# A change to a kernel

A Trainium2 kernel in Tile for eight cores. Each change is traced through the code before it is run; then its result is given, and at the end why.

## The inputs

From the reference program:

~~~python
kernel_name = 'mk_conv_preact_d2_conv_nhwc64_r2_232b6f'
~~~

The reference program's inputs, by name, type and shape, before any split over the cores:

~~~text
x: bfloat16 [8, 128, 128, 32]
L0_conv_w15: bfloat16 [5, 5, 96, 32]
L0_conv_b15: bfloat16 [32]
L0_conv_w25: bfloat16 [5, 5, 32, 32]
L0_conv_b25: bfloat16 [32]
L0_conv_w13: bfloat16 [3, 3, 96, 32]
L0_conv_b13: bfloat16 [32]
L0_conv_w23: bfloat16 [3, 3, 32, 32]
L0_conv_b23: bfloat16 [32]
L0_conv_w12: bfloat16 [2, 2, 96, 32]
L0_conv_b12: bfloat16 [32]
L0_conv_w22: bfloat16 [2, 2, 32, 32]
L0_conv_b22: bfloat16 [32]
L0_conv_wd1: bfloat16 [3, 3, 32, 32]
L0_conv_bd1: bfloat16 [32]
L0_conv_wd2: bfloat16 [3, 3, 32, 32]
L0_conv_bd2: bfloat16 [32]
L0_conv_wd3: bfloat16 [3, 3, 32, 32]
L0_conv_bd3: bfloat16 [32]
L0_conv_wca: bfloat16 [1, 1, 32, 96]
L0_conv_bca: bfloat16 [96]
L0_conv_wcb: bfloat16 [3, 3, 128, 32]
L0_conv_bcb: bfloat16 [32]
L0_conv_bn_gamma: bfloat16 [32]
L0_conv_bn_beta: bfloat16 [32]
L0_conv_bn_mean: bfloat16 [32]
L0_conv_bn_var: bfloat16 [32]
L0_conv_whf: bfloat16 [1, 1, 96, 32]
L0_conv_bhf: bfloat16 [32]
L1_conv_codebook: bfloat16 [512, 32]
~~~

## The kernel

This version passes the check below.

~~~python
import numpy as np
import concourse.bass as bass
import concourse.tile as tile
from concourse import mybir
from concourse.libnrt import (
    TRN2_NUM_CORES_PER_NODE as NODE,
    PhysicalAddress,
    get_dma_mask_from_physical,
    logical_to_physical_core_id,
)
AF = mybir.ActivationFunctionType
ALU = mybir.AluOpType
AX = mybir.AxisListType
F32 = mybir.dt.float32
F16 = mybir.dt.float16
BF16 = mybir.dt.bfloat16
I32 = mybir.dt.int32
U32 = mybir.dt.uint32
U16 = mybir.dt.uint16
def input_shard_spec():
    return {"x": (("core_a", "core_b", "hbm"), None, None, None)}
def _route(logical, parity):
    me = logical_to_physical_core_id(logical, parity, trn_type="TRN2")
    root = logical_to_physical_core_id(logical - logical % 8, parity, trn_type="TRN2")
    return me, root, get_dma_mask_from_physical(me, root)
LAYOUT16 = {}
LAYOUT32 = {}
def _consts():
    p = np.arange(128)
    c = p % 32
    b = p // 32
    eye32 = (c[:, None] == c[None, :]).astype(np.float32)
    parts16 = []
    def add16(name, a):
        a = np.asarray(a, np.float32).reshape(128, -1)
        off = sum(q.shape[1] for q in parts16)
        LAYOUT16[name] = (off, a.shape[1])
        parts16.append(a)
    vl = np.zeros((128, 64))
    vh = np.zeros((128, 64))
    for h2 in range(64):
        vl[2 * h2, h2] = vl[2 * h2 + 1, h2] = 0.5
        vh[2 * h2, h2], vh[2 * h2 + 1, h2] = -0.5, 0.5
    add16("VL", vl)
    add16("VH", vh)
    add16("ID", np.eye(128))
    sgn = np.array([[1, -1, -1, 1], [1, -1, 1, -1], [1, 1, -1, -1], [1, 1, 1, 1]], np.float32)
    m1 = np.zeros((128, 128))
    for pb in range(4):
        for pos in range(4):
            for ch in range(32):
                m1[32 * pb + ch, 32 * pos + ch] = 0.5 * sgn[pos, pb]
    add16("M1", m1)
    m3 = np.zeros((128, 4, 128))
    for g in range(4):
        for pos in range(4):
            for ch in range(32):
                m3[32 * g + ch, g, 32 * pos + ch] = 0.5
    add16("M3", m3)
    sel = np.zeros((128, 2, 64))
    for pos in range(4):
        i, j = pos // 2, pos % 2
        for ch in range(32):
            sel[32 * pos + ch, i, 32 * j + ch] = 1
    add16("SEL", sel)
    ca = np.zeros((128, 128))
    ca[p % 32 == 0] = 1
    ca[p % 32 == 1] = 4096
    add16("CA", ca)
    add16("CB", np.full((128, 128), 128.0))
    add16("CC", np.full((128, 128), 1.0 / 32.0))
    add16("RB", np.full((128, 512), -3072.0))
    add16("RC", np.tile(np.where(np.arange(512) < 256, np.arange(512) / 512.0, 0.5), (128, 1)))
    k16 = np.concatenate(parts16, 1).astype(np.float16)
    parts32 = []
    def add32(name, a):
        a = np.asarray(a, np.float32).reshape(128, -1)
        off = sum(q.shape[1] for q in parts32)
        LAYOUT32[name] = (off, a.shape[1])
        parts32.append(a)
    add32("A", 0.25 * eye32)
    add32("B", 0.5 * eye32 * (b[:, None] == 0))
    add32("ONES", np.ones((128, 128)))
    add32("NHALF", np.full((128, 128), -0.5))
    add32("eps3", np.full((128, 1), 1e-3))
    add32("pm5", np.full((128, 1), -0.5))
    add32("pp5", np.full((128, 1), 0.5))
    add32("nm2", np.where(b == 0, -2.0, 0.0))
    add32("mhl", np.where(b >= 2, 1.0, 0.0))
    add32("slh", np.where(b < 2, -0.5, 0.5))
    add32("mh", np.where(c == 0, 1.0, 0.0))
    add32("mB", np.where(c == 1, 3072.0, 0.0))
    k32 = np.concatenate(parts32, 1).astype(np.float32)
    return k16, k32
def kernel(tc, ins, outs):
    nc = tc.nc
    PSUM = bass.MemoryType.PSUM
    k16, k32 = _consts()
    d16 = nc.inline_tensor(k16)
    d32 = nc.inline_tensor(k32)
    V, S, G, T = nc.vector, nc.scalar, nc.gpsimd, nc.tensor
    I = {k.replace("L0_conv_", "").replace("L1_conv_", ""): v for k, v in ins.items()}
    mm = T.matmul
    pools = []
    def pool(name, **kw):
        cm = tc.tile_pool(name=name, **kw)
        p = cm.__enter__()
        pools.append(cm)
        return p
    sp = pool("sb", bufs=1)
    dp = pool("db", bufs=2)
    def sb(name, shape, dt):
        return sp.tile(shape, dt, name=name)
    xs = sp.tile([128, 4096], BF16, tag="big0", name="xs")
    xv = I["x"][0].rearrange("h w c -> h (w c)")
    c16 = sb("c16", list(k16.shape), F16)
    c32 = sb("c32", list(k32.shape), F32)
    def K16(n):
        o, l = LAYOUT16[n]
        return c16[:, o:o + l]
    def K32(n):
        o, l = LAYOUT32[n]
        return c32[:, o:o + l]
    TB = {5: 0, 3: 25, 2: 34}
    W2B = {5: 0, 3: 30, 2: 48}
    OFF = {5: 2, 3: 1, 2: 0}
    w1r = sb("w1r", [128, 38, 32], BF16)
    vec = sb("vec", [16, 128], BF16)
    w2 = sb("w2", [128, 60, 32], BF16)
    wd = sb("wd", [128, 27, 64], BF16)
    wca = sb("wca", [128, 128], BF16)
    wcb = sb("wcb", [128, 9, 32], BF16)
    whf = sb("whf", [128, 32], BF16)
    cbn = sb("cbn", [128, 4, 32], BF16)
    V.memset(vec[:], 40.0)
    V.memset(w1r[0:32], 0.0)
    V.memset(wca[:, 0:32], 0.0)
    V.memset(w2[:], 0.0)
    V.memset(wd[:], 0.0)
    V.memset(whf[0:32], 0.0)
    nc.sync.dma_start(xs[:, 0:1024], xv[:, 0:1024])
    nc.scalar.dma_start(c16[:, :256], d16[:, :256])
    nc.scalar.dma_start(xs[:, 1024:2048], xv[:, 1024:2048])
    nc.sync.dma_start(xs[:, 2048:3072], xv[:, 2048:3072])
    nc.scalar.dma_start(xs[:, 3072:4096], xv[:, 3072:4096])
    nc.sync.dma_start(c32[:], d32[:])
    for k in (2, 3, 5):
        nc.sync.dma_start(w1r[32:128, TB[k]:TB[k] + k * k, :], I["w1%d" % k].rearrange("a b i o -> i (a b) o"))
    nc.sync.dma_start(cbn[:], I["codebook"].rearrange("(k p) c -> p k c", p=128))
    names = ["b15", "b13", "b12", "b25", "b23", "b22", "bd1", "bd2", "bd3", "bcb", "bn_gamma", "bn_beta", "bn_mean", "bn_var", "bhf"]
    for r, n in enumerate(names):
        (nc.sync, G)[r % 2].dma_start(vec[r:r + 1, :].rearrange("p (q c) -> p q c", q=4), I[n][:].unsqueeze(0).broadcast_to([4, 32]).unsqueeze(0))
    G.dma_start(vec[15:16, 32:128], I["bca"][:].unsqueeze(0))
    for k in (2, 3, 5):
        for q in range(4):
            p0 = 3 - OFF[k] - q % 2
            for a in range(k):
                nc.sync.dma_start(w2[32 * q:32 * q + 32, W2B[k] + 6 * a + p0:W2B[k] + 6 * a + p0 + k, :], I["w2%d" % k][a].rearrange("b i o -> i b o"))
    nc.sync.dma_start(c16[:, 256:], d16[:, 256:])
    nc.sync.dma_start(whf[32:128], I["whf"][0, 0])
    for l in range(3):
        for q in range(4):
            nc.sync.dma_start(wd[32 * q:32 * q + 32, 9 * l:9 * l + 9, 32 * (q % 2):32 * (q % 2) + 32], I["wd%d" % (l + 1)].rearrange("a b i o -> i (a b) o"))
    for q in range(4):
        nc.sync.dma_start(wca[32 * q:32 * q + 32, 32:128], I["wca"][0, 0])
    nc.sync.dma_start(wcb[:], I["wcb"].rearrange("a b i o -> i (a b) o"))
    evs = [sb("ev%d" % w, [128, 8, 512], BF16) for w in range(7)]
    for e in evs:
        nc.sync.dma_start(e[:].rearrange("p r f -> p (r f)"), xv)
    def border(eng, t, pr, pc):
        R, C = t.shape[-2], t.shape[-1]
        eng.memset(t[:, 0:pr, :], 0.0)
        eng.memset(t[:, R - pr:R, :], 0.0)
        eng.memset(t[:, pr:R - pr, 0:pc], 0.0)
        eng.memset(t[:, pr:R - pr, C - pc:C], 0.0)
    H = sb("H", [128, 68, 68], F16)
    border(V, H, 2, 2)
    Y = {k: sb("Y%d" % k, [128, 36, 34], F16) for k in (5, 3, 2)}
    for k in (2, 3, 5):
        border(V if k < 5 else G, Y[k], 2, 1)
    A = [sb("A%d" % i, [128, 34, 34], F16) for i in range(3)]
    for t in A:
        border(G, t, 1, 1)
    B = sb("B", [128, 2, 18, 34], F16)
    for r in range(2):
        border(G, B[:, r], 1, 1)
    P = sb("P", [128, 66, 2, 34], F16)
    for j in range(2):
        border(G, P[:, :, j], 1, 1)
    def powr(out, a, e):
        G.tensor_tensor(out, a, K32("pm5" if e < 0 else "pp5"), op=ALU.pow)
    lh = sp.tile([128, 64, 2, 32], F16, tag="big1", name="lh")
    xp = xs[:].rearrange("h (w j c) -> h w j c", j=2, c=32)
    for q in range(4):
        sl = slice(16 * q, 16 * q + 16)
        V.tensor_tensor(lh[:, sl, 0, :], xp[:, sl, 0, :], xp[:, sl, 1, :], op=ALU.add)
        V.tensor_tensor(lh[:, sl, 1, :], xp[:, sl, 1, :], xp[:, sl, 0, :], op=ALU.subtract)
    st = sb("st", [128, 8, 6], F32)
    vt = sb("vt", [128, 16], F32)
    with tc.tile_pool(name="ps1", bufs=1, space=PSUM) as pp:
        for q in range(8):
            ps = pp.tile([128, 512], F32, tag="dw", bufs=5, name="dw")
            for w in range(8):
                w2i = 8 * q + w
                for bd in range(4):
                    mm(ps[32 * bd:32 * bd + 32, 64 * w:64 * w + 64], lh[:, w2i, bd // 2, :], K16("VH" if bd % 2 else "VL"),
                       start=(w == 0), stop=(w == 7), skip_group_check=True)
            S.activation(H[:, 2:66, 2 + 8 * q:10 + 8 * q].rearrange("p h w -> p w h"), ps[:].rearrange("p (w h) -> p w h", w=8), AF.Identity)
            V.bn_stats(st[:, q, :], ps[:])
        mv = sb("mv", [128, 2], F32)
        V.bn_aggr(mv[:], st[:])
        ex = sb("ex", [128, 1], F32)
        V.scalar_tensor_tensor(ex[:], mv[:, 0:1], mv[:, 0:1], mv[:, 1:2], op0=ALU.mult, op1=ALU.add)
        pst = pp.tile([128, 2], F32, tag="sm", bufs=2, name="pst")
        mm(pst[:, 0:1], K32("A"), ex[:], start=True, stop=True, skip_group_check=True)
        mm(pst[:, 1:2], K32("B"), mv[:, 0:1], start=True, stop=True, skip_group_check=True)
        sm = sb("sm", [128, 2], F32)
        V.tensor_copy(sm[:], pst[:])
        vv = sb("vv", [128, 1], F32)
        V.scalar_tensor_tensor(vv[:], sm[:, 1:2], sm[:, 1:2], sm[:, 0:1], op0=ALU.mult, op1=ALU.subtract)
        V.tensor_scalar(vv[:], vv[:], -1.0, 1e-5, op0=ALU.mult, op1=ALU.add)
        rs = sb("rs", [128, 1], F32)
        powr(rs[:], vv[:], -0.5)
        w1 = sb("w1", [128, 38, 32], F16)
        V.tensor_scalar(w1[:, 0:25], w1r[:, 0:25], rs[:], None, op0=ALU.mult)
        V.tensor_scalar(w1[:, 25:38], w1r[:, 25:38], rs[:], None, op0=ALU.mult)
    def lrelu(dst, u):
        V.scalar_tensor_tensor(dst, u, 0.3, u, op0=ALU.mult, op1=ALU.max)
    hs = sb("hs", [128, 1], F32)
    hfn = sp.tile([128, 64, 2, 32], F16, tag="big2", name="hfn")
    dg = sb("dg", [128, 1], F32)
    M1s = sb("M1s", [128, 128], F16)
    M2 = sb("M2", [128, 4, 32], F16)
    bhp = sb("bhp", [128, 1], F32)
    bds = sb("bds", [128, 4], F32)
    bd3 = sb("bd3", [128, 4], F32)
    sg = sb("sg", [128, 2], F32)
    vb = sb("vb", [128, 1], F32)
    def small():
        V.tensor_scalar(hs[:], sm[:, 1:2], K32("nm2"), rs[:], op0=ALU.mult, op1=ALU.mult)
        G.tensor_scalar(hfn[:], H[:, 2:66, 2:66].rearrange("p r (x j) -> p r j x", j=2), rs[:], hs[:], op0=ALU.mult, op1=ALU.add)
        V.tensor_scalar(dg[:], K32("mhl"), rs[:], 1.0, op0=ALU.mult, op1=ALU.add)
        V.tensor_scalar(M1s[:], K16("M1"), dg[:], None, op0=ALU.mult)
        for q in range(4):
            V.tensor_scalar(M2[:, q, :], whf[:], -0.5 if q < 2 else 0.5, None, op0=ALU.mult)
        V.tensor_scalar(bhp[:], vt[:, 14:15], K32("slh"), None, op0=ALU.mult)
        for l, e in enumerate((3, 5, 7)):
            V.tensor_scalar(bds[:, l:l + 1], vt[:, 6 + l:7 + l], 2.0 ** -e, None, op0=ALU.mult)
        V.tensor_copy(bds[:, 3:4], vt[:, 3:4])
        V.tensor_scalar(bd3[:], bds[:], 0.3, None, op0=ALU.mult)
        V.tensor_tensor(vb[:], vt[:, 13:14], K32("eps3"), op=ALU.add)
        powr(vb[:], vb[:], -0.5)
        V.tensor_tensor(sg[:, 0:1], vb[:], vt[:, 10:11], op=ALU.mult)
        V.tensor_tensor(sg[:, 1:2], vt[:, 9:10], vt[:, 12:13], op=ALU.subtract)
        V.tensor_scalar(sg[:, 1:2], sg[:, 1:2], sg[:, 0:1], vt[:, 11:12], op0=ALU.mult, op1=ALU.add)
    cbT = sb("cbT", [128, 512], F32)
    cbq = sb("cbq", [128, 512], F32)
    tab = sb("tab", [128, 1536, 2], BF16)
    cmx = sb("cmx", [128, 2], F32)
    nq = sb("nq", [128, 512], F32)
    cbe = sb("cbe", [128, 4, 2, 8, 16], BF16)
    def codebook_a(pc):
        cbr = sb("cbr", [128, 4, 4, 32], BF16)
        for q in range(4):
            V.tensor_copy(cbr[:, :, q, :], cbn[:])
        for q in range(8):
            G.tensor_copy(cbe[:, :, :, q, :], cbn[:].rearrange("p k (q e) -> p k e q", e=2))
        for k in range(4):
            mm(pc[:, 128 * k:128 * k + 128], cbr[:, k].rearrange("p q c -> p (q c)"), K16("ID"), start=(k == 0), stop=(k == 3), skip_group_check=True)
        V.tensor_copy(cbT[:], pc[:])
        V.tensor_tensor(cbq[:], cbT[:], cbT[:], op=ALU.mult)
        V.tensor_tensor(cbT[:, 256:], cbT[:, 256:], cbT[:, :256], op=ALU.subtract)
        G.memset(tab[:, 0:512], 0.0)
        G.memset(tab[:, 1024:1536], 0.0)
    def codebook_b(ztile1):
        for e in range(2):
            pt = ztile1()
            for k in range(4):
                mm(pt[:, 128 * k:128 * k + 128], cbe[:, k, e].rearrange("p q c -> p (q c)"), K16("ID"), start=(k == 0), stop=(k == 3), skip_group_check=True)
            S.activation(tab[:, 512:1024, e], pt[:], AF.Identity)
        pn = ztile1()
        mm(pn[:], K32("NHALF")[0:32, :], cbq[0:32, :], start=True, stop=True)
        V.tensor_copy(nq[:], pn[:])
        V.tensor_reduce(cmx[:, 0:1], nq[:], axis=AX.X, op=ALU.min)
        V.tensor_scalar(cmx[:, 0:1], cmx[:, 0:1], -1.0, 1e-30, op0=ALU.mult, op1=ALU.add)
        V.tensor_scalar(cmx[:, 1:2], cmx[:, 0:1], 2.0, None, op0=ALU.mult)
        V.tensor_tensor(nq[:, 256:], nq[:, 256:], nq[:, :256], op=ALU.subtract)
    xf = sp.tile([128, 4, 64, 16], F16, tag="big0", name="xf")
    xg = sp.tile([128, 64, 64], F16, tag="big1", name="xg")
    st2 = sb("st2", [128, 8, 6], F32)
    am16 = sb("am16", [128, 512], F16)
    am = sb("am", [128, 3], F32)
    with tc.tile_pool(name="ps2", bufs=1, space=PSUM, reuse_waits="tile") as pp:
        def ztile1():
            return pp.tile([128, 512], F32, tag="z", bufs=8, name="z")
        def ztile():
            return [ztile1() for _ in range(4)]
        def r16(ap):
            return ap.rearrange("p (a b) -> p a b", a=16)
        def evac(dst, pz, bias):
            for b in range(2):
                u = dp.tile([128, 512], F16, tag="u", bufs=4, name="u")
                S.activation(u[:], pz[b][:], AF.Identity, bias=bias)
                lrelu(dst(b), r16(u[:]))
        def evac_fast(dst, pz, n, scale):
            us = [dp.tile([128, 512], F16, tag="u", bufs=4, name="u") for _ in range(2)]
            w = dp.tile([128, 512], F16, tag="w", name="w")
            for b in range(2):
                S.activation(us[b][:], pz[b][:], AF.Identity, bias=bds[:, n:n + 1], scale=scale)
            V.tensor_scalar(w[:], pz[0][:], 0.3 * scale, bd3[:, n:n + 1], op0=ALU.mult, op1=ALU.add)
            V.tensor_tensor(dst(0), r16(us[0][:]), r16(w[:]), op=ALU.max)
            lrelu(dst(1), r16(us[1][:]))
        def cols(D, rows, j):
            return D[:, rows, 2 + j:65 + j:2]
        def conv1(k, bi, extra=None):
            ps = [ztile1(), ztile1()]
            for h in range(2):
                for t in range(k * k):
                    dy, dx = t // k - OFF[k], t % k - OFF[k]
                    for g in range(4):
                        r0 = 2 + 32 * (g // 2) + 16 * h + dy
                        mm(ps[h][32 * g:32 * g + 32, :], w1[:, TB[k] + t, :], cols(H, slice(r0, r0 + 16), g % 2 + dx),
                           start=(t == 0), stop=(t == k * k - 1), skip_group_check=True)
            if extra:
                extra()
            D = Y[k]
            evac(lambda b: D[:, 2 + 16 * b:18 + 16 * b, 1:33], ps, vt[:, bi:bi + 1])
            if k != 2:
                V.tensor_copy(D[64:128, 0:2, 1:33], D[0:64, 32:34, 1:33])
            V.tensor_copy(D[0:64, 34:36, 1:33], D[64:128, 2:4, 1:33])
        def pvec():
            pv = ztile1()[:, 0:16]
            mm(pv, vec[:], K16("ID")[0:16, 0:16], start=True, stop=True)
            V.tensor_copy(vt[:], pv)
            small()
        conv1(2, 2, pvec)
        conv1(3, 1)
        codebook_a(ztile1())
        conv1(5, 0)
        codebook_b(ztile1)
        def conv2(k):
            pz = [ztile1(), ztile1()]
            shifts = (0, 1) if k == 2 else (-1, 0, 1)
            for a in range(k):
                for s_ in shifts:
                    for i in range(2):
                        for p in range(2):
                            r0 = 2 + i + a - OFF[k]
                            o = W2B[k] + 6 * a + 2 * s_ + 2
                            mm(pz[p][64 * i:64 * i + 64, :], w2[64 * p:64 * p + 64, o:o + 2, :].rearrange("p a b -> p (a b)"),
                               Y[k][64 * p:64 * p + 64, r0:r0 + 31:2, 1 + s_:33 + s_],
                               start=(a == 0 and s_ == shifts[0]), stop=(a == k - 1 and s_ == 1), skip_group_check=True)
            return pz
        def inner(D):
            return lambda b: D[:, 1 + 16 * b:17 + 16 * b, 1:33]
        def flat(D):
            return lambda b: D[:, b].rearrange("p (a b) -> p a b", a=16)
        v2 = sb("v2", [128, 2, 512], F16)
        v3 = sb("v3", [128, 2, 512], F16)
        evac(flat(v2), conv2(2), vt[:, 5:6])
        evac(flat(v3), conv2(3), vt[:, 4:5])
        for b in range(2):
            V.tensor_tensor(inner(A[0])(b), flat(v2)(b), flat(v3)(b), op=ALU.add)
        evac_fast(inner(A[1]), conv2(5), 3, 1.0)
        def tap(l, pz, D, h, t, start, stop):
            dy, dx = t // 3 - 1, t % 3 - 1
            for R in range(2):
                mm(pz[R][64 * h:64 * h + 64, :], wd[64 * R:64 * R + 64, 9 * l + t, :],
                   D[64 * R:64 * R + 64, 1 + 16 * h + dy:17 + 16 * h + dy, 1 + dx:33 + dx], start=start, stop=stop, skip_group_check=True)
        UP, MID, DN = (0, 1, 2), (3, 4, 5), (6, 7, 8)
        ORDER = [(0, t) for t in MID + UP] + [(1, t) for t in MID + DN + UP] + [(0, t) for t in DN]
        def from_A(l, pz, D, first, last):
            for h, t in ORDER:
                tap(l, pz, D, h, t, first and t == 3, last and t == (8, 2)[h])
        pz = [ztile1(), ztile1()]
        from_A(0, pz, A[0], True, False)
        from_A(0, pz, A[1], False, True)
        evac_fast(lambda R: B[:, R, 1:17, 1:33], pz, 0, 2.0 ** -3)
        for R in range(2):
            V.tensor_copy(B[64:128, R, 0, 1:33], B[0:64, R, 16, 1:33])
            V.tensor_copy(B[0:64, R, 17, 1:33], B[64:128, R, 1, 1:33])
        pz = [ztile1(), ztile1()]
        for R in range(2):
            for t in MID + UP + DN:
                dy, dx = t // 3 - 1, t % 3 - 1
                for h in range(2):
                    mm(pz[h][64 * R:64 * R + 64, :], wd[64 * h:64 * h + 64, 9 + t, :], B[64 * h:64 * h + 64, R, 1 + dy:17 + dy, 1 + dx:33 + dx],
                       start=(t == 3), stop=(t == 8), skip_group_check=True)
        evac_fast(inner(A[2]), pz, 1, 2.0 ** -2)
        pz = [ztile1(), ztile1()]
        from_A(2, pz, A[2], True, True)
        d3 = sb("d3", [128, 2, 512], F16)
        evac_fast(flat(d3), pz, 2, 2.0 ** -2)
        S.preload_act_table(AF.Sigmoid)
        for h in range(2):
            pz = ztile()
            for g in range(4):
                mm(pz[g][:], wca[32 * g:32 * g + 32, :], d3[32 * g:32 * g + 32, :, 256 * h:256 * h + 256], start=True, stop=True)
            al = [dp.tile([128, 512], F16, tag="al%d" % g, name="al") for g in range(4)]
            for g in range(4):
                S.activation(al[g][:], pz[g][:], AF.Sigmoid, bias=vt[:, 15:16], scale=2.0 ** 7)
                r0, j = 32 * (g // 2) + 16 * h, 1 - g % 2
                V.tensor_tensor(P[:, 1 + r0:17 + r0, j, 1:33].rearrange("p (y i) x -> p i y x", i=2), al[g][:].rearrange("p (i y x) -> p i y x", i=2, y=8),
                                hfn[:, r0:r0 + 16, j, :].rearrange("p (y i) x -> p i y x", i=2), op=ALU.mult)
        S.preload_act_table(AF.Silu)
        m3 = K16("M3").rearrange("p (g n) -> p g n", g=4)
        pL = sb("pL", [128, 1024], F16)
        def x1_high(px, h):
            for g in range(4):
                r0 = 32 * (g // 2) + 16 * h
                mm(px[g][:], M1s[:], cols(H, slice(2 + r0, 18 + r0), g % 2), start=True, stop=False)
                mm(px[g][:], M2[:].rearrange("p q c -> p (q c)"), P[:, 1 + r0:17 + r0, g % 2, 1:33], start=False, stop=False)
        def x1_low(px, h):
            for g in range(4):
                p, j = g // 2, g % 2
                r0 = 32 * p + 16 * h
                q = 4 * h + g
                ps = px[g][:]
                ch = xf[:, 2 * p + h, j::2, :]
                mm(ps, m3[:, g, :], pL[:, 512 * h:512 * h + 512], start=False, stop=True)
                S.activation(ch.rearrange("p w h -> p h w"), ps.rearrange("p (h w) -> p h w", h=16), AF.Identity, bias=bhp[:])
                V.bn_stats(st2[:, q, :], ps)
                if q in (2, 5):
                    V.tensor_reduce(am[:, q // 5:q // 5 + 1], ch, axis=AX.XY, op=ALU.max, apply_absolute_value=True)
                elif q == 0:
                    S.activation(am16[:], ps, AF.Abs, bias=bhp[:])
                else:
                    xa = dp.tile([128, 512], F16, tag="xa", name="xa")
                    S.activation(xa[:], ps, AF.Abs, bias=bhp[:])
                    V.tensor_tensor(am16[:], am16[:], xa[:], op=ALU.max)
                G.tensor_copy(xg[:, j::2, r0:r0 + 16], ch)
        def gated(h, ts):
            for t in ts:
                dy, dx = t // 3 - 1, t % 3 - 1
                for g in range(4):
                    r0 = 1 + 32 * (g // 2) + 16 * h + dy
                    xx = g % 2 + dx
                    mm(pc[h][32 * g:32 * g + 32, :], wcb[:, t, :], P[:, r0:r0 + 16, xx % 2, 1 + xx // 2:33 + xx // 2],
                       start=(t == 3), stop=(t == 8), skip_group_check=True)
        def silu(h):
            S.activation(pL[:, 512 * h:512 * h + 512], pc[h][:], AF.Silu, bias=sg[:, 1:2], scale=sg[:, 0:1])
        px0 = ztile()
        x1_high(px0, 0)
        pc = [ztile1(), ztile1()]
        gated(0, MID + UP + DN)
        silu(0)
        gated(1, MID)
        x1_low(px0, 0)
        gated(1, UP + DN)
        silu(1)
        px1 = ztile()
        x1_high(px1, 1)
        x1_low(px1, 1)
    with tc.tile_pool(name="ps3", bufs=1, space=PSUM, reuse_waits="tile") as pp:
        mv2 = sb("mv2", [128, 3], F32)
        V.bn_aggr(mv2[:, 0:2], st2[:])
        V.tensor_tensor(mv2[:, 0:1], mv2[:, 0:1], bhp[:], op=ALU.add)
        V.scalar_tensor_tensor(mv2[:, 1:2], mv2[:, 0:1], mv2[:, 0:1], mv2[:, 1:2], op0=ALU.mult, op1=ALU.add)
        pst = pp.tile([128, 512], F32, tag="po", bufs=1, name="pst2")[:, 0:2]
        mm(pst, K32("A"), mv2[:, 0:2], start=True, stop=True)
        V.tensor_reduce(am[:, 2:3], am16[:], axis=AX.X, op=ALU.max)
        s2 = sb("s2", [128, 2], F32)
        V.tensor_copy(s2[:], pst)
        v2 = sb("v2s", [128, 1], F32)
        V.scalar_tensor_tensor(v2[:], s2[:, 0:1], s2[:, 0:1], s2[:, 1:2], op0=ALU.mult, op1=ALU.subtract)
        V.tensor_scalar(v2[:], v2[:], -1.0, 1e-5, op0=ALU.mult, op1=ALU.add)
        rs2 = sb("rs2", [128, 1], F32)
        powr(rs2[:], v2[:], -0.5)
        nm = sb("nm", [128, 1], F32)
        V.tensor_scalar(nm[:], s2[:, 0:1], -1.0, None, op0=ALU.mult)
        V.tensor_reduce(mv2[:, 2:3], am[:], axis=AX.X, op=ALU.max)
        ab = sb("ab", [128, 2], F32)
        V.scalar_tensor_tensor(ab[:, 0:1], nm[:], s2[:, 0:1], mv2[:, 2:3], op0=ALU.max, op1=ALU.add)
        xcs = {}
        def centre(W, eng):
            xcs[W] = dp.tile([128, 4, 128], F16, tag="xc", name="xc")
            eng.tensor_scalar(xcs[W][:], xf[:, :, 8 * W:8 * W + 8, :].rearrange("p s w h -> p s (w h)"), s2[:, 0:1], None, op0=ALU.subtract)
        V.tensor_scalar(ab[:, 0:1], ab[:, 0:1], rs2[:], None, op0=ALU.mult)
        V.tensor_tensor(ab[:, 1:2], ab[:, 0:1], ab[:, 0:1], op=ALU.mult)
        centre(0, V)
        centre(1, V)
        pr = pp.tile([128, 512], F32, tag="D", bufs=3, name="pr")[:, 0:1]
        mm(pr, K32("ONES"), ab[:, 1:2], start=True, stop=True)
        r2 = sb("r2", [128, 1], F32)
        V.tensor_scalar(r2[:], pr, cmx[:, 1:2], None, op0=ALU.mult)
        powr(r2[:], r2[:], 0.5)
        sc = sb("sc", [128, 1], F32)
        V.tensor_scalar(sc[:], r2[:], cmx[:, 0:1], 1.0 / 32000.0, op0=ALU.add, op1=ALU.mult)
        V.reciprocal(sc[:], sc[:])
        rc = sb("rc", [128, 1], F32)
        V.tensor_tensor(rc[:], rs2[:], sc[:], op=ALU.mult)
        cbs = sb("cbs", [128, 512], F16)
        S.activation(cbs[:], cbT[:], AF.Copy, scale=rc[:])
        mhs = sb("mhs", [128, 1], F32)
        V.tensor_tensor(mhs[:], K32("mh"), sc[:], op=ALU.mult)
        rA = sb("rA", [128, 512], F16)
        V.tensor_scalar(rA[:], nq[:], mhs[:], K32("mB"), op0=ALU.mult, op1=ALU.add)
        ident = K16("ID")
        sel = K16("SEL").rearrange("p (i n) -> p i n", i=2)
        ixs = [sb("ix%d" % i, [128, 17], U16) for i in range(2)]
        ixh = [sb("ixh%d" % i, [128, 9], U16) for i in range(2)]
        for t in ixs + ixh:
            V.memset(t[:], 512)
        evs.append(sp.tile([128, 8, 512], BF16, tag="big2", name="ev7"))
        nc.sync.dma_start(evs[7][:].rearrange("p r f -> p (r f)"), xv)
        obs = [sb("ob%d" % w, [128, 512], BF16) for w in range(8)]
        ov = outs[0].rearrange("r (h i) w c -> i h r (w c)", i=2)
        gts = {}
        tasks = [(W, sp_, pos) for W in range(8) for sp_ in range(2) for pos in range(4)]
        slot, keys, rls = {}, {}, {}
        def quarter(n, ph, k):
            W, sp_, pos = tasks[n]
            d = ph < 2
            step, v = 2 * (ph % 2) + k // 2, k % 2
            q = 32 * pos
            cols = slice(256 * d, 256 * d + 256)
            lhs, rhs = (
                (xcs[W][q:q + 32, 2 * sp_ + v, :], cbs[q:q + 32, cols]),
                (K16("CA")[q:q + 32, :], rA[q:q + 32, cols]),
                (K16("CB")[q:q + 32, :], K16("RB")[q:q + 32, cols]),
                (K16("CC")[q:q + 32, :], K16("RC")[q:q + 32, cols]),
            )[step]
            mm(slot[n][d][:, 256 * v:256 * v + 256], lhs, rhs, start=(step == 0 and v == 0), stop=(step == 3), skip_group_check=True)
        def column(W, s4, i, j):
            return 8 * j + 4 * i + s4 if W < 7 else 8 * (s4 // 2) + 4 * j + 2 * i + s4 % 2
        def relu(n):
            rls[n] = dp.tile([128, 2, 256], F32, tag="rl", bufs=3, name="rl")
            S.activation(rls[n][:], slot[n][1][:].rearrange("p (v n) -> p v n", v=2), AF.Relu)
        def fold(n):
            W, sp_, pos = tasks[n]
            for v in range(2):
                kc = column(W, 2 * sp_ + v, pos // 2, pos % 2)
                V.tensor_tensor_reduce(dp.tile([128, 256], BF16, tag="junk", bufs=6, name="junk")[:], slot[n][0][:, 256 * v:256 * v + 256], rls[n][:, v], 1.0, -1e9, ALU.add, ALU.max, keys[W][:, kc:kc + 1])
        def gather(key, c0, nc_, ix):
            ki = dp.tile([128, 16], I32, tag="ki", name="ki")
            V.tensor_scalar(ki[:, 0:nc_], key[:, c0:c0 + nc_], 512.0, None, op0=ALU.mult)
            V.tensor_scalar(ix[:, 0:nc_], ki[:].bitcast(U16).rearrange("p (n e) -> p n e", e=2)[:, 0:nc_, 0], 511, 512, op0=ALU.bitwise_and, op1=ALU.bitwise_or)
            n = {16: 257, 8: 131}[nc_]
            gt = dp.tile([128, 257], U32, tag="gt", name="gt")
            G.indirect_copy(gt[:, 0:n], tab[:].rearrange("p n e -> p (n e)").bitcast(U32), ix[:, 0:nc_ + 1], i_know_this_is_slow=True)
            return gt
        def emit(W, gt, cc, part=None):
            po = pp.tile([128, 512], F32, tag="po", bufs=1, name="po")
            rows, p0, hs = (64, 0, 0) if part is None else (32, 64 * part, 32 * part)
            for g in range(8):
                for i in range(2):
                    q = p0 + rows * i
                    mm(po[q:q + rows, 64 * g:64 * g + 64], xg[:, 8 * W + g, hs:hs + rows], sel[:, i, :],
                       start=(g == 0), stop=False, skip_group_check=True)
            span = slice(p0, p0 + 2 * rows)
            gb = gt[:].bitcast(BF16)[:, 0:8 * rows].rearrange("p (j n e) -> p j n e", j=2, e=2)
            pov = po[span].rearrange("p (g j q e) -> p j e g q", g=8, j=2, e=2)
            for j in range(2):
                for e in range(2):
                    mm(pov[:, j, e], gb[:, j, :, e], ident, start=False, stop=(j == 1 and e == 1), skip_group_check=True)
            S.activation(obs[W][span], po[span], AF.Identity)
            sem = cc.sems[W if part is None else 7 + part]
            for arm in tc.SwitchCoreId([mybir.EngineType.Pool], n=4 * NODE):
                rank, parity = arm.logical % 8, arm.node_id_4 & 1
                me, root, mask = _route(arm.logical, parity)
                assert me == arm.pa.phys
                dst = PhysicalAddress.from_phys(root)
                cc.remote_dma(evs[W][span, rank, :], obs[W][span], remote_sem=sem, pid=dst.pnc, routing_id=dst.rid, dma_engine_mask=mask)
                if rank == 0:
                    total = sum(_route(arm.logical + r, parity)[2].bit_count() for r in range(8))
                    cc.wait_inc(sem, total, acquire=[evs[W][span]])
            for i in range(2):
                if part is None:
                    nc.sync.dma_start(ov[i][:, :, 512 * W:512 * W + 512], evs[W][64 * i:64 * i + 64])
                else:
                    q = p0 + 32 * i
                    (nc.sync, nc.scalar)[i].dma_start(ov[i][32 * part:32 * part + 32, :, 512 * W:512 * W + 512], evs[W][q:q + 32])
        with tc.collective(replica_groups=[list(range(8))], shared_outs=[e[:] for e in evs], sems=9) as cc:
            T_ = len(tasks)
            for n in range(T_ + 3):
                if n < T_:
                    W = tasks[n][0]
                    if n % 8 == 0:
                        keys[W] = dp.tile([128, 16], F32, tag="key", name="key")
                    if n % 8 == 2 and 1 <= W < 7:
                        centre(W + 1, G)
                    slot[n] = [pp.tile([128, 512], F32, tag="R", bufs=4, name="R"), pp.tile([128, 512], F32, tag="D", bufs=3, name="D")]
                for k in range(4):
                    for ph in (3, 2, 1, 0):
                        if 0 <= n - ph < T_:
                            quarter(n - ph, ph, k)
                if 0 <= n - 1 < T_:
                    relu(n - 1)
                m = n - 3
                if m >= 0:
                    fold(m)
                    W = tasks[m][0]
                    if W < 7 and m % 8 == 7:
                        gts[W] = gather(keys[W], 0, 16, ixs[W % 2])
                    if W == 7 and m % 4 == 3:
                        part = int(m % 8 == 7)
                        gts[7 + part] = gather(keys[W], 8 * part, 8, ixh[part])
                    if m % 8 == 3 and W > 0:
                        emit(W - 1, gts[W - 1], cc)
            emit(7, gts[7], cc, 0)
            emit(7, gts[8], cc, 1)
    for cm_ in reversed(pools):
        cm_.__exit__(None, None, None)
~~~

## The check

Each version is built for the chip and then run in the instruction-level simulator with its race detector on. The run must end, and the outputs must be finite and agree with the reference within bounds. A version can fail by a data race, a semaphore race, a deadlock, NaN or inf, wrong values, a read of memory that it has not written, or a refusal by the build. The simulator fills memory that was never written with NaN and refuses most reads of bytes that still belong to an earlier tile. Tile gives a tile its slot at its first write; tiles of one tag take their slots in the order in which the code first writes them, while other ready work may be reordered; a deadlock over slots is found when the kernel is built. The race detector takes semaphore waits and drains, with what follows from them, as order. Queue order serves between TensorE's matmuls and transposes, except in the row-tile case below; on another engine it does not order a compute instruction's write after an earlier compute instruction's read, whatever the distance. It also counts as data races, when nothing orders them, two engines on one PSUM bank and 32-partition quadrant, reads included; two matmuls from different row tiles of one tiling mode into one bank and quadrant; and two Pool instructions in which different Q7 cores both read or both write the same 16 partitions, the cores being counted from each operand's start partition. A wait on an engine's compute instruction covers its earlier compute instructions. Most reads of SBUF or PSUM bytes last written under another tensor's name are refused, padding included.

## Change 1, to the kernel above

~~~diff
--- before.py
+++ after.py
@@ -111,6 +111,7 @@
     dp = pool("db", bufs=2)
     def sb(name, shape, dt):
         return sp.tile(shape, dt, name=name)
+    S.preload_act_table(AF.Silu)
     xs = sp.tile([128, 4096], BF16, tag="big0", name="xs")
     xv = I["x"][0].rearrange("h w c -> h (w c)")
     c16 = sb("c16", list(k16.shape), F16)
@@ -212,8 +213,15 @@
         ex = sb("ex", [128, 1], F32)
         V.scalar_tensor_tensor(ex[:], mv[:, 0:1], mv[:, 0:1], mv[:, 1:2], op0=ALU.mult, op1=ALU.add)
         pst = pp.tile([128, 2], F32, tag="sm", bufs=2, name="pst")
+        wm = pp.tile([128, 512], F32, tag="wm", name="wm")
+        def warm(n):
+            flat = lh[:].rearrange("p a b c -> p (a b c)")
+            for _ in range(n):
+                mm(wm[:], flat[:, 0:128], flat[:, 0:512], start=True, stop=True)
+        warm(7)
         mm(pst[:, 0:1], K32("A"), ex[:], start=True, stop=True, skip_group_check=True)
         mm(pst[:, 1:2], K32("B"), mv[:, 0:1], start=True, stop=True, skip_group_check=True)
+        warm(7)
         sm = sb("sm", [128, 2], F32)
         V.tensor_copy(sm[:], pst[:])
         vv = sb("vv", [128, 1], F32)
@@ -227,6 +235,8 @@
     def lrelu(dst, u):
         V.scalar_tensor_tensor(dst, u, 0.3, u, op0=ALU.mult, op1=ALU.max)
     hs = sb("hs", [128, 1], F32)
+    hrs = sb("hrs", [128, 1], F32)
+    hb = sb("hb", [128, 1], F32)
     hfn = sp.tile([128, 64, 2, 32], F16, tag="big2", name="hfn")
     dg = sb("dg", [128, 1], F32)
     M1s = sb("M1s", [128, 128], F16)
@@ -237,8 +247,10 @@
     sg = sb("sg", [128, 2], F32)
     vb = sb("vb", [128, 1], F32)
     def small():
-        V.tensor_scalar(hs[:], sm[:, 1:2], K32("nm2"), rs[:], op0=ALU.mult, op1=ALU.mult)
-        G.tensor_scalar(hfn[:], H[:, 2:66, 2:66].rearrange("p r (x j) -> p r j x", j=2), rs[:], hs[:], op0=ALU.mult, op1=ALU.add)
+        V.tensor_scalar(hrs[:], rs[:], 0.5, None, op0=ALU.mult)
+        V.tensor_scalar(hs[:], sm[:, 1:2], K32("nm2"), hrs[:], op0=ALU.mult, op1=ALU.mult)
+        V.tensor_scalar(hb[:], vt[:, 15:16], 0.5, None, op0=ALU.mult)
+        G.tensor_scalar(hfn[:], H[:, 2:66, 2:66].rearrange("p r (x j) -> p r j x", j=2), hrs[:], hs[:], op0=ALU.mult, op1=ALU.add)
         V.tensor_scalar(dg[:], K32("mhl"), rs[:], 1.0, op0=ALU.mult, op1=ALU.add)
         V.tensor_scalar(M1s[:], K16("M1"), dg[:], None, op0=ALU.mult)
         for q in range(4):
@@ -289,12 +301,12 @@
     xg = sp.tile([128, 64, 64], F16, tag="big1", name="xg")
     st2 = sb("st2", [128, 8, 6], F32)
     am16 = sb("am16", [128, 512], F16)
-    am = sb("am", [128, 3], F32)
+    am = sb("am", [128, 4], F32)
     with tc.tile_pool(name="ps2", bufs=1, space=PSUM, reuse_waits="tile") as pp:
         def ztile1():
-            return pp.tile([128, 512], F32, tag="z", bufs=8, name="z")
-        def ztile():
-            return [ztile1() for _ in range(4)]
+            return pp.tile([128, 512], F32, tag="z", bufs=4, name="z")
+        def xtile1():
+            return pp.tile([128, 512], F32, tag="x", bufs=4, name="x")
         def r16(ap):
             return ap.rearrange("p (a b) -> p a b", a=16)
         def evac(dst, pz, bias):
@@ -305,11 +317,15 @@
         def evac_fast(dst, pz, n, scale):
             us = [dp.tile([128, 512], F16, tag="u", bufs=4, name="u") for _ in range(2)]
             w = dp.tile([128, 512], F16, tag="w", name="w")
-            for b in range(2):
-                S.activation(us[b][:], pz[b][:], AF.Identity, bias=bds[:, n:n + 1], scale=scale)
-            V.tensor_scalar(w[:], pz[0][:], 0.3 * scale, bd3[:, n:n + 1], op0=ALU.mult, op1=ALU.add)
-            V.tensor_tensor(dst(0), r16(us[0][:]), r16(w[:]), op=ALU.max)
-            lrelu(dst(1), r16(us[1][:]))
+            bias = bds[:, n:n + 1]
+            S.activation(us[0][:], pz[0][:], AF.Identity, bias=bias, scale=scale)
+            V.tensor_scalar(us[1][:], pz[1][:], scale, bias, op0=ALU.mult, op1=ALU.add)
+            S.activation(w[:], pz[1][:], AF.Identity, bias=bd3[:, n:n + 1], scale=0.3 * scale)
+            lrelu(dst(0), r16(us[0][:]))
+            V.tensor_tensor(dst(1), r16(us[1][:]), r16(w[:]), op=ALU.max)
+        def warm(t, n, lhs, rhs):
+            for _ in range(n):
+                mm(t, lhs, rhs, start=True, stop=True, skip_group_check=True)
         def cols(D, rows, j):
             return D[:, rows, 2 + j:65 + j:2]
         def conv1(k, bi, extra=None):
@@ -338,6 +354,11 @@
         codebook_a(ztile1())
         conv1(5, 0)
         codebook_b(ztile1)
+        def unit(u):
+            return 16 * (u // 2), u % 2
+        def high_bands(ps, u):
+            r0, j = unit(u)
+            mm(ps[:], M1s[:], cols(H, slice(2 + r0, 18 + r0), j), start=True, stop=False)
         def conv2(k):
             pz = [ztile1(), ztile1()]
             shifts = (0, 1) if k == 2 else (-1, 0, 1)
@@ -376,9 +397,9 @@
         from_A(0, pz, A[0], True, False)
         from_A(0, pz, A[1], False, True)
         evac_fast(lambda R: B[:, R, 1:17, 1:33], pz, 0, 2.0 ** -3)
-        for R in range(2):
-            V.tensor_copy(B[64:128, R, 0, 1:33], B[0:64, R, 16, 1:33])
-            V.tensor_copy(B[0:64, R, 17, 1:33], B[64:128, R, 1, 1:33])
+        for R, eng in enumerate((G, V)):
+            eng.tensor_copy(B[64:128, R, 0, 1:33], B[0:64, R, 16, 1:33])
+            eng.tensor_copy(B[0:64, R, 17, 1:33], B[64:128, R, 1, 1:33])
         pz = [ztile1(), ztile1()]
         for R in range(2):
             for t in MID + UP + DN:
@@ -386,79 +407,98 @@
                 for h in range(2):
                     mm(pz[h][64 * R:64 * R + 64, :], wd[64 * h:64 * h + 64, 9 + t, :], B[64 * h:64 * h + 64, R, 1 + dy:17 + dy, 1 + dx:33 + dx],
                        start=(t == 3), stop=(t == 8), skip_group_check=True)
+        px = [xtile1() for _ in range(4)]
+        for u in range(4):
+            high_bands(px[u], u)
         evac_fast(inner(A[2]), pz, 1, 2.0 ** -2)
         pz = [ztile1(), ztile1()]
         from_A(2, pz, A[2], True, True)
         d3 = sb("d3", [128, 2, 512], F16)
         evac_fast(flat(d3), pz, 2, 2.0 ** -2)
-        S.preload_act_table(AF.Sigmoid)
-        for h in range(2):
-            pz = ztile()
-            for g in range(4):
-                mm(pz[g][:], wca[32 * g:32 * g + 32, :], d3[32 * g:32 * g + 32, :, 256 * h:256 * h + 256], start=True, stop=True)
-            al = [dp.tile([128, 512], F16, tag="al%d" % g, name="al") for g in range(4)]
-            for g in range(4):
-                S.activation(al[g][:], pz[g][:], AF.Sigmoid, bias=vt[:, 15:16], scale=2.0 ** 7)
-                r0, j = 32 * (g // 2) + 16 * h, 1 - g % 2
-                V.tensor_tensor(P[:, 1 + r0:17 + r0, j, 1:33].rearrange("p (y i) x -> p i y x", i=2), al[g][:].rearrange("p (i y x) -> p i y x", i=2, y=8),
-                                hfn[:, r0:r0 + 16, j, :].rearrange("p (y i) x -> p i y x", i=2), op=ALU.mult)
-        S.preload_act_table(AF.Silu)
+        al = []
+        for u in range(8):
+            r0, j = unit(u)
+            p, e = u // 4, 1 - j
+            q = 64 * p + 32 * e
+            pz = ztile1()
+            if u == 0:
+                warm(pz[:], 5, K16("ID"), K16("RB"))
+            mm(pz[:], wca[q:q + 32, :], d3[q:q + 32, :, 256 * (u // 2 % 2):256 * (u // 2 % 2) + 256], start=True, stop=True)
+            al = dp.tile([128, 512], F32, tag="al", bufs=3, name="al")
+            S.activation(al[:], pz[:], AF.Tanh, bias=hb[:], scale=2.0 ** 6)
+            V.scalar_tensor_tensor(P[:, 1 + r0:17 + r0, j, 1:33].rearrange("p (y i) x -> p i y x", i=2), al[:].rearrange("p (i y x) -> p i y x", i=2, y=8), 1.0,
+                                   hfn[:, r0:r0 + 16, j, :].rearrange("p (y i) x -> p i y x", i=2), op0=ALU.add, op1=ALU.mult)
         m3 = K16("M3").rearrange("p (g n) -> p g n", g=4)
         pL = sb("pL", [128, 1024], F16)
-        def x1_high(px, h):
-            for g in range(4):
-                r0 = 32 * (g // 2) + 16 * h
-                mm(px[g][:], M1s[:], cols(H, slice(2 + r0, 18 + r0), g % 2), start=True, stop=False)
-                mm(px[g][:], M2[:].rearrange("p q c -> p (q c)"), P[:, 1 + r0:17 + r0, g % 2, 1:33], start=False, stop=False)
-        def x1_low(px, h):
-            for g in range(4):
-                p, j = g // 2, g % 2
-                r0 = 32 * p + 16 * h
-                q = 4 * h + g
-                ps = px[g][:]
-                ch = xf[:, 2 * p + h, j::2, :]
-                mm(ps, m3[:, g, :], pL[:, 512 * h:512 * h + 512], start=False, stop=True)
-                S.activation(ch.rearrange("p w h -> p h w"), ps.rearrange("p (h w) -> p h w", h=16), AF.Identity, bias=bhp[:])
-                V.bn_stats(st2[:, q, :], ps)
-                if q in (2, 5):
-                    V.tensor_reduce(am[:, q // 5:q // 5 + 1], ch, axis=AX.XY, op=ALU.max, apply_absolute_value=True)
-                elif q == 0:
-                    S.activation(am16[:], ps, AF.Abs, bias=bhp[:])
-                else:
-                    xa = dp.tile([128, 512], F16, tag="xa", name="xa")
-                    S.activation(xa[:], ps, AF.Abs, bias=bhp[:])
-                    V.tensor_tensor(am16[:], am16[:], xa[:], op=ALU.max)
-                G.tensor_copy(xg[:, j::2, r0:r0 + 16], ch)
-        def gated(h, ts):
+        def attended(ps, u):
+            r0, j = unit(u)
+            mm(ps[:], M2[:].rearrange("p q c -> p (q c)"), P[:, 1 + r0:17 + r0, j, 1:33], start=False, stop=False)
+        def x1_low(px, u):
+            b, j = u // 2, u % 2
+            r0 = 16 * b
+            ps = px[:]
+            ch = xf[:, b, j::2, :]
+            mm(ps, m3[:, u % 4, :], pL[:, 512 * (u // 4):512 * (u // 4) + 512], start=False, stop=True)
+            if u >= 4:
+                V.bn_stats(st2[:, u, :], ps)
+            S.activation(ch.rearrange("p w h -> p h w"), ps.rearrange("p (h w) -> p h w", h=16), AF.Identity, bias=bhp[:])
+            if u < 4:
+                V.bn_stats(st2[:, u, :], ps)
+            if u in (1, 3, 5):
+                V.tensor_reduce(am[:, u // 2:u // 2 + 1], ch, axis=AX.XY, op=ALU.max, apply_absolute_value=True)
+            elif u == 0:
+                S.activation(am16[:], ps, AF.Abs, bias=bhp[:])
+            else:
+                xa = dp.tile([128, 512], F16, tag="xa", name="xa")
+                S.activation(xa[:], ps, AF.Abs, bias=bhp[:])
+                V.tensor_tensor(am16[:], am16[:], xa[:], op=ALU.max)
+            G.tensor_copy(xg[:, j::2, r0:r0 + 16], ch)
+        def gated(h, ts, gs):
             for t in ts:
                 dy, dx = t // 3 - 1, t % 3 - 1
-                for g in range(4):
-                    r0 = 1 + 32 * (g // 2) + 16 * h + dy
+                for g in gs:
+                    r0 = 1 + 32 * h + 16 * (g // 2) + dy
                     xx = g % 2 + dx
                     mm(pc[h][32 * g:32 * g + 32, :], wcb[:, t, :], P[:, r0:r0 + 16, xx % 2, 1 + xx // 2:33 + xx // 2],
                        start=(t == 3), stop=(t == 8), skip_group_check=True)
         def silu(h):
             S.activation(pL[:, 512 * h:512 * h + 512], pc[h][:], AF.Silu, bias=sg[:, 1:2], scale=sg[:, 0:1])
-        px0 = ztile()
-        x1_high(px0, 0)
         pc = [ztile1(), ztile1()]
-        gated(0, MID + UP + DN)
+        for u in range(4):
+            attended(px[u], u)
+        gated(0, MID + UP, range(4))
+        gated(0, DN, (0, 1))
+        gated(0, DN, (2, 3))
         silu(0)
-        gated(1, MID)
-        x1_low(px0, 0)
-        gated(1, UP + DN)
-        silu(1)
-        px1 = ztile()
-        x1_high(px1, 1)
-        x1_low(px1, 1)
+        px += [ztile1(), ztile1()]
+        for u in (4, 5):
+            high_bands(px[u], u)
+            attended(px[u], u)
+        for u in range(4):
+            x1_low(px[u], u)
+            if u == 0:
+                gated(1, MID + UP + DN, range(4))
+                silu(1)
+        px += [xtile1(), xtile1()]
+        for u in (6, 7):
+            high_bands(px[u], u)
+            attended(px[u], u)
+        for u in range(4, 8):
+            x1_low(px[u], u)
     with tc.tile_pool(name="ps3", bufs=1, space=PSUM, reuse_waits="tile") as pp:
         mv2 = sb("mv2", [128, 3], F32)
         V.bn_aggr(mv2[:, 0:2], st2[:])
         V.tensor_tensor(mv2[:, 0:1], mv2[:, 0:1], bhp[:], op=ALU.add)
         V.scalar_tensor_tensor(mv2[:, 1:2], mv2[:, 0:1], mv2[:, 0:1], mv2[:, 1:2], op0=ALU.mult, op1=ALU.add)
         pst = pp.tile([128, 512], F32, tag="po", bufs=1, name="pst2")[:, 0:2]
+        wm = pp.tile([128, 512], F32, tag="R", bufs=4, name="wm")
+        def warm(n):
+            for _ in range(n):
+                mm(wm[:], K16("ID"), K16("RB"), start=True, stop=True)
+        warm(8)
         mm(pst, K32("A"), mv2[:, 0:2], start=True, stop=True)
-        V.tensor_reduce(am[:, 2:3], am16[:], axis=AX.X, op=ALU.max)
+        warm(4)
+        V.tensor_reduce(am[:, 3:4], am16[:], axis=AX.X, op=ALU.max)
         s2 = sb("s2", [128, 2], F32)
         V.tensor_copy(s2[:], pst)
         v2 = sb("v2s", [128, 1], F32)
@@ -481,6 +521,7 @@
         centre(1, V)
         pr = pp.tile([128, 512], F32, tag="D", bufs=3, name="pr")[:, 0:1]
         mm(pr, K32("ONES"), ab[:, 1:2], start=True, stop=True)
+        warm(5)
         r2 = sb("r2", [128, 1], F32)
         V.tensor_scalar(r2[:], pr, cmx[:, 1:2], None, op0=ALU.mult)
         powr(r2[:], r2[:], 0.5)
~~~

### Trace

1. The diff in order.
 - A Silu table preload is added at the top.
 - `ps1` gains tag `wm` and 14 warm matmuls that read `lh`.
 - `hrs` and `hb` are added, and `hs`/`hfn` are halved.
 - `am` grows to four columns.
 - `ps2` is split into tag `z` (4) and tag `x` (4).
 - `evac_fast` swaps engines on its second half.
 - `unit` and `high_bands` are added.
 - The `B` halo copies for R=0 move to Pool.
 - The gate becomes Tanh over eight units, with `al` F32 in 3 bufs.
 - `x1_low`, `gated` and the final order are rewritten by unit.
 - `ps3` gains `wm` in tag `R` and warm matmuls.

2. PSUM totals. `ps1` holds dw 5, sm 2 and wm 1 (pool default), which is 8 banks. `ps2` holds 4 + 4 = 8. `ps3` is unchanged at po 1, R 4, D 3. All fit exactly.

3. Warm matmuls in `ps1`. `flat[:, 0:512]` is w 0..7 of `lh`, written by the q=0 pair of Vector adds and subtracts. Stationary is [128,128], moving is [128,512], output is one bank, and every call has start and stop. Nothing reads `wm`, and it shares its bank with no other live tile. `xg` takes `lh`'s slot (big1) only in `x1_low`, after its readers.

4. Gate arithmetic. sigmoid(z) = 0.5(1 + tanh(z/2)). The scale goes from 2^7 to 2^6, and `hb` is half of `vt[:, 15:16]`. `hfn` is H·(rs/2) + sm·nm2·(rs/2), exactly half of the old value. The added 1.0 and the product restore the old result. For channels 0..31 the bias is 40/2 = 20 and the weights are zero, so tanh is 1 and the gate is 1. `hb` and `hrs` are written in `small()` before their readers. Both inputs of the Vector operation start at partition 0.

5. Unit indices. Old g, h gave r0 = 32(g//2)+16h and j = 1−g%2.
 - u=0: r0 0, j 0, e 1, q 32, columns 0:256. Old g=1, h=0 gives r0 0, j 0.
 - u=3: r0 16, j 1, q 0, columns 256:512. Old g=0, h=1 gives r0 16, j 1.
 - u=7: r0 48, j 1, q 64, columns 256:512. Old g=2, h=1 gives 48 and 1.
 The maps agree.

6. Does `warm(pz[:], 5, ...)` before a 32-row matmul in the same bank break the row-tile rule? The warm matmuls use K=128 and the following one uses K=32, so they are not two row tiles of one tiling mode. `emit` likewise puts 64-row matmuls and then K=128 matmuls into one bank. The real matmul has start=True over all 128 partitions and 512 columns, so the warm values disappear. ID and RB are finite and loaded by DMA.

7. `gated`. `pc[h]` quadrant g now holds block 2h + g//2 and parity g%2. `x1_low` reads `m3[:, u%4]` and half u//4. For u=6: half 1, g 2, block 3, parity 0, and `xf[:, 3, 0::2]` matches. For u=1: half 0, g 1, block 0, parity 1. `gated(0, DN)` for g=2,3 reads P row 33, from units 4 and 5, which are written earlier in the code. Each g starts at t=3 in its own quadrant, and the zero region is bank × quadrant by the Trainium skill's page on PSUM, so no start clears another group.

8. Slots of tag `z`. Before the gate, at most three are held together (conv1's pair and `pv`, whose `vt` the evacuation needs), so four suffice. Unit tiles go free after the Tanh, which needs an `al` slot freed by Vector. The later first writes are pc[0], px[4], px[5], pc[1]: four. px[4] stays open until `silu(1)`, which needs pc[1]; pc[1] has the fourth slot. No cycle.

9. Slots of tag `x`. px[0..3] fill four. px[6] and px[7] wait for px[0] and px[1], which end with `x1_low` 0 and 1. Those need only `silu(0)`, so this closes. Their groups stay open across other matmuls, but in banks nothing else writes.

10. `evac_fast`. Vector writes `us[1] = scale·pz[1] + bias`, Scalar writes `w = 0.3·scale·pz[1] + bd3`, and the max is the leaky ReLU. Both engines read bank pz[1]; Tile serializes same-bank pairs of two engines within a tensor. The first-write order in tag `u` is us[0], us[1], with 4 bufs.

11. `am`. u=1,3,5 fill columns 0,1,2, and column 3 comes from `am16`. u=0,2,4,6,7 feed `am16`. All eight units are covered and all four columns are written before the reduce.

12. Pool copies. `B[64:128, 0, 0] <- B[0:64, 0, 16]`, then `B[0:64, 0, 17] <- B[64:128, 0, 1]`. Between the two, rows 16 and 1 are only read and rows 0 and 17 only written, so they share no bytes. Counted from operand starts, cores 0-3 serve both. Against each other, writes cover 64:128 and 0:64, and reads 0:64 and 64:128, so no 16 partitions are shared in one direction.

13. Do they meet a full-width Pool instruction? The nearest earlier ones are `G.memset(tab[:, 0:512], 0.0)` and `G.memset(tab[:, 1024:1536], 0.0)`, where core 4 writes partitions 64-79; in the copy core 0 writes them. No data edge joins `tab` to `B`. `hfn` is covered through the later `vb` power, which Vector awaits. A later `xg` copy follows PE's read of `B`. The memset pair has no printed consumer that B's producers await. Whether Tile emits a Pool self-wait here does not show; this remains a possible race, not a certain one.

14. `ps3` warm. `wm` is the first tile of R and frees after `warm(5)`. Task 3 then takes that slot, with PE alone having written it. The `ab` and `pr` chain is unchanged.

15. SBUF. The old `al` took 4 tags × 2 × 1 KiB = 8 KiB; the new one takes 3 × 2 KiB = 6 KiB. The small vectors do not consume the difference.

16. Weighing. Arithmetic, indices, banks and slots all close. The riskiest new access is the Pool copy into `B[64:128]` after the `tab` memsets. Its bytes are ordered by Tile's edges, and only the core-sharing clause is left open. The forecast is a pass, with a data race as the alternative.

Verdict before the run: it passes the check (chance of passing: 64 in 100).

### Result

The version was refused by the build.

~~~text
AssertionError: scalar_tensor_tensor: in1 lowers to [[4096, 128], [64, 2], [128, 8], [1, 32]], which has 3 free dimensions of more than one element; the compiler back end takes at most two besides the partition dimension (contiguous dimensions merge: slice or rearrange the operand so that they do, or issue one scalar_tensor_tensor per outer index) (the compiler back end: "ScalarTensorTensor instruction requires 2D or 3D inputs")
~~~

## Trying a fix

The message rejects `in1` of a `scalar_tensor_tensor`: `[4096, 128]` is the partition dimension, and `[64, 2]`, `[128, 8]`, `[1, 32]` are i, y and x of the `hfn` view in the gate. One `hfn` row is 2·32 = 64 elements, so i steps 64 and y steps 128; i stands outside y, and x spans only one parity, so nothing merges. Change 1 set this off by replacing `V.tensor_tensor` with `V.scalar_tensor_tensor` on the same views; the `P` output has three free dimensions too. A repair must give every operand at most two. Issuing one operation per i does so, and leaves the Tanh, the halved `hfn` and the bank reads as they are. The `lrelu` calls pass at most two free dimensions, so no other printed place needs mending.

~~~diff
--- before.py
+++ after.py
@@ -427,6 +427,7 @@
             al = dp.tile([128, 512], F32, tag="al", bufs=3, name="al")
             S.activation(al[:], pz[:], AF.Tanh, bias=hb[:], scale=2.0 ** 6)
-            V.scalar_tensor_tensor(P[:, 1 + r0:17 + r0, j, 1:33].rearrange("p (y i) x -> p i y x", i=2), al[:].rearrange("p (i y x) -> p i y x", i=2, y=8), 1.0,
-                                   hfn[:, r0:r0 + 16, j, :].rearrange("p (y i) x -> p i y x", i=2), op0=ALU.add, op1=ALU.mult)
+            for i in range(2):
+                V.scalar_tensor_tensor(P[:, 1 + r0 + i:17 + r0:2, j, 1:33], al[:, 256 * i:256 * i + 256].rearrange("p (y x) -> p y x", y=8), 1.0,
+                                       hfn[:, r0 + i:r0 + 16:2, j, :], op0=ALU.add, op1=ALU.mult)
         m3 = K16("M3").rearrange("p (g n) -> p g n", g=4)
         pL = sb("pL", [128, 1024], F16)
~~~

Each i now takes eight rows of 32 from `P` and `hfn` and 256 contiguous values of `al`, so every operand has at most two free dimensions and the written elements are the same. No slot or space total moves. The risk is what the refusal hid: the Pool halo copies into `B[64:128]` may race with the full-width `tab` memsets, because different cores write those partitions and no printed wait joins them. That leaves a pass moderately likely. Chance of passing: 62 in 100.

The patched version passed the check.

The run confirms that two free dimensions per operand are accepted and that the values agree; the patched version was not run on a chip. The patch cures the fault and keeps the Tanh gate whole. It gives up only the single Vector instruction per unit, issuing two. Writing `al` in image order from the Tanh is another possible place, untried. The feared race of the halo copies was not reported. The try's sentence that a repair must give every operand at most two free dimensions goes further than the message, which names `in1` and quotes a rule about inputs; the patch also narrows the output, so the run does not show whether the output had to change.

## Why change 1 failed

An input of `scalar_tensor_tensor` may have at most two free dimensions of more than one element after contiguous ones merge; the rule comes from the message itself. The output view of `P` has three as well, with steps 68, 136 and 1, but the message does not name it. The old kernel passed the same `P` and `hfn` views to `tensor_tensor`, and was accepted, so the different instruction protected these lines.

On a chip. The build refuses this version, so no program exists and nothing reaches a chip.

The trace in hindsight. Step 4 went wrong. For the new gate instruction it checked the algebra and wrote "Both inputs of the Vector operation start at partition 0", which tests the quadrants alone. It never wrote out the steps of `.rearrange("p (y i) x -> p i y x", i=2)`, and so took over views that only `tensor_tensor` had been shown to accept. The `lrelu` calls show the contrast: they work on views like `D[:, 1 + 16 * b:17 + 16 * b, 1:33]` with two free dimensions.

Step 16 repeated the omission with "Arithmetic, indices, banks and slots all close", with operand legality missing from the list. Step 6's comparison with `emit` was also wrong, though it did not cause this failure: the 64 there counts output rows, and `xg[:, 8 * W + g, hs:hs + rows]` spans all 128 partitions, so every matmul in `emit` has K=128 and gives no example of K=128 beside K=32 in one bank. Step 13's possible race between the Pool copies into `B` and the `tab` memsets was not this failure. The patched version left those lines as they were, and it passed the race detector.

To carry over. Wherever a change adds a `scalar_tensor_tensor`, also in place of an accepted `tensor_tensor`, write out the steps and counts of each tensor input, merge what is contiguous, and check that at most two free dimensions of more than one element remain. Whether the output is held to the same limit is not shown here, so look at it too.
